# Filler transposes added between the stages of the TensorE prologue

A Trainium2 kernel in raw Bass, reviewed for correctness before it was run.

## The reference

~~~python
import numpy as np
import jax
import jax.numpy as jnp
def _softmax(x, axis=-1):
    return jax.nn.softmax(x, axis=axis)
def _gelu(x):
    return jax.nn.gelu(x, approximate=True)
def _silu(x):
    return jax.nn.silu(x)
def _sigmoid(x):
    return jax.nn.sigmoid(x)
def _layernorm(x, axis=-1, eps=1e-05):
    m = jnp.mean(x, axis=axis, keepdims=True)
    v = jnp.var(x, axis=axis, keepdims=True)
    return (x - m) / jnp.sqrt(v + eps)
def _scatter_add(tgt, idx, src, axis=0):
    return tgt.at[idx].add(src)
def _segment_sum(src, seg, n):
    return jax.ops.segment_sum(src, seg, n)
kernel_name = 'mk_recurrent_d1_jaxref_r8_319757'
def setup_inputs(seed: int=0):
    np.random.seed(seed)
    _w = jnp.asarray
    def _L0_attn_setup():
        import jax, jax.numpy as jnp
        import numpy as np
        D_MODEL = 128
        N_SCALES = 2
        R_MIN, R_MAX = (0.9, 0.999)
        TH_MIN, TH_MAX = (0.01, 1.0)
        B, S, D_IN = (4, 512, 128)
        D_PER = D_MODEL // N_SCALES
        def _scan_op(q_i, q_j):
            a_i, b_i = q_i
            a_j, b_j = q_j
            return (a_i * a_j, a_j * b_i + b_j)
        key = jax.random.key(seed)
        ks = jax.random.split(key, 16)
        scale = 1.0 / np.sqrt(D_IN)
        inp = {'x': jax.random.normal(ks[0], (B, S, D_IN), jnp.float32)}
        k = 1
        for i in range(N_SCALES):
            inp[f'W_re{i}'] = jax.random.normal(ks[k], (D_IN, D_PER), jnp.float32) * scale
            k += 1
            inp[f'b_re{i}'] = jnp.zeros((D_PER,), jnp.float32)
            inp[f'W_im{i}'] = jax.random.normal(ks[k], (D_IN, D_PER), jnp.float32) * scale
            k += 1
            inp[f'b_im{i}'] = jnp.zeros((D_PER,), jnp.float32)
        inp['W_gate'] = jax.random.normal(ks[k], (D_MODEL, D_MODEL), jnp.float32) * (1.0 / np.sqrt(D_MODEL))
        inp['b_gate'] = jnp.zeros((D_MODEL,), jnp.float32)
        return inp
    _L0_attn_in = _L0_attn_setup()
    def _L0_ffn_setup():
        import jax, jax.numpy as jnp
        import numpy as np
        B, T, D = (1, 128, 128)
        E, S, H = (8, 2, 512)
        key = jax.random.key(seed)
        kx, kg, k1, k2, k3 = jax.random.split(key, 5)
        X = jax.random.normal(kx, (B, T, D), jnp.float32)
        Wg = jax.random.normal(kg, (D, E), jnp.float32) * 0.02
        bg = jnp.zeros((E,), jnp.float32)
        W1 = jax.random.normal(k1, (E, D, H), jnp.float32) * 0.02
        W3 = jax.random.normal(k3, (E, D, H), jnp.float32) * 0.02
        W2 = jax.random.normal(k2, (E, H, D), jnp.float32) * 0.02
        return {'X': X, 'Wg': Wg, 'bg': bg, 'W1': W1, 'W2': W2, 'W3': W3}
    _L0_ffn_in = _L0_ffn_setup()
    _d = {'L0_attn_x': _L0_attn_in['x'], 'L0_attn_W_re0': _L0_attn_in['W_re0'], 'L0_attn_b_re0': _L0_attn_in['b_re0'], 'L0_attn_W_im0': _L0_attn_in['W_im0'], 'L0_attn_b_im0': _L0_attn_in['b_im0'], 'L0_attn_W_re1': _L0_attn_in['W_re1'], 'L0_attn_b_re1': _L0_attn_in['b_re1'], 'L0_attn_W_im1': _L0_attn_in['W_im1'], 'L0_attn_b_im1': _L0_attn_in['b_im1'], 'L0_attn_W_gate': _L0_attn_in['W_gate'], 'L0_attn_b_gate': _L0_attn_in['b_gate'], 'L0_ffn_Wg': _L0_ffn_in['Wg'], 'L0_ffn_bg': _L0_ffn_in['bg'], 'L0_ffn_W1': _L0_ffn_in['W1'], 'L0_ffn_W2': _L0_ffn_in['W2'], 'L0_ffn_W3': _L0_ffn_in['W3']}
    _x0 = _d['L0_attn_x']
    _d['L0_attn_x'] = jax.random.normal(jax.random.fold_in(jax.random.key(seed), 1), (16, 256, 128), dtype=_x0.dtype)
    del _x0
    return _d
def reference(L0_attn_x, L0_attn_W_re0, L0_attn_b_re0, L0_attn_W_im0, L0_attn_b_im0, L0_attn_W_re1, L0_attn_b_re1, L0_attn_W_im1, L0_attn_b_im1, L0_attn_W_gate, L0_attn_b_gate, L0_ffn_Wg, L0_ffn_bg, L0_ffn_W1, L0_ffn_W2, L0_ffn_W3):
    def _L0_attn_ref(x, W_re0, b_re0, W_im0, b_im0, W_re1, b_re1, W_im1, b_im1, W_gate, b_gate):
        import jax, jax.numpy as jnp
        import numpy as np
        D_MODEL = 128
        N_SCALES = 2
        R_MIN, R_MAX = (0.9, 0.999)
        TH_MIN, TH_MAX = (0.01, 1.0)
        B, S, D_IN = (4, 512, 128)
        D_PER = D_MODEL // N_SCALES
        def _scan_op(q_i, q_j):
            a_i, b_i = q_i
            a_j, b_j = q_j
            return (a_i * a_j, a_j * b_i + b_j)
        r_vals = np.linspace(R_MAX, R_MIN, N_SCALES)
        th_vals = np.linspace(TH_MIN, TH_MAX, N_SCALES)
        Ws = [(W_re0, b_re0, W_im0, b_im0), (W_re1, b_re1, W_im1, b_im1)]
        h_scales = []
        for i in range(N_SCALES):
            r = float(r_vals[i])
            theta = float(th_vals[i])
            a_c = np.complex64(r * np.exp(1j * theta))
            W_re, b_re, W_im, b_im = Ws[i]
            b = (x @ W_re + b_re + 1j * (x @ W_im + b_im)).astype(jnp.complex64) * (1.0 - r)
            a = jnp.full(b.shape, a_c, dtype=jnp.complex64)
            _, h = jax.lax.associative_scan(_scan_op, (a, b), axis=1)
            h_scales.append(h.real)
        h = jnp.concatenate(h_scales, axis=-1)
        gate = jax.nn.sigmoid(h @ W_gate + b_gate)
        return gate * h
    def _L0_ffn_ref(X, Wg, bg, W1, W2, W3):
        import jax, jax.numpy as jnp
        import numpy as np
        B, T, D = (1, 128, 128)
        E, S, H = (8, 2, 512)
        logits = jnp.einsum('btd,de->bte', X, Wg) + bg
        topv, topi = jax.lax.top_k(logits, S)
        w = jax.nn.softmax(topv, axis=-1)
        xs = X[:, :, None, :] * w[..., None]
        out = X
        for e in range(E):
            h = jax.nn.silu(jnp.einsum('btsd,dh->btsh', xs, W1[e])) * jnp.einsum('btsd,dh->btsh', xs, W3[e])
            y = jnp.einsum('btsh,hd->btsd', h, W2[e])
            mask = (topi == e)[..., None]
            out = out + jnp.where(mask, y, 0.0).sum(axis=2)
        return out
    x = L0_attn_x
    xn = _layernorm(x, axis=-1)
    s = _L0_attn_ref(xn, L0_attn_W_re0, L0_attn_b_re0, L0_attn_W_im0, L0_attn_b_im0, L0_attn_W_re1, L0_attn_b_re1, L0_attn_W_im1, L0_attn_b_im1, L0_attn_W_gate, L0_attn_b_gate)
    g = _silu(_L0_ffn_ref(xn, L0_ffn_Wg, L0_ffn_bg, L0_ffn_W1, L0_ffn_W2, L0_ffn_W3))
    x = x + s * g
    return x
_drawn_inputs = setup_inputs
def setup_inputs(seed=0):
    import zlib
    import numpy as np
    out = dict(_drawn_inputs(seed))
    spreads = {'L0_attn_b_re0': (0.0, 0.8),
     'L0_attn_b_im0': (0.0, 0.8),
     'L0_attn_b_re1': (0.0, 0.8),
     'L0_attn_b_im1': (0.0, 0.8),
     'L0_attn_b_gate': (0.0, 0.8),
     'L0_ffn_bg': (0.0, 0.8)}
    factors = {'L0_attn_W_re0': 8.0,
     'L0_attn_W_im0': 8.0,
     'L0_attn_W_gate': 8.0,
     'L0_ffn_Wg': 8.0,
     'L0_ffn_W1': 8.0,
     'L0_ffn_W2': 8.0,
     'L0_ffn_W3': 8.0}
    for name, (base, spread) in spreads.items():
        noise = np.random.default_rng([zlib.crc32(name.encode()), seed]).standard_normal(out[name].shape)
        drawn = base * np.exp(spread * noise) if base else spread * noise
        out[name] = jnp.asarray(drawn.astype(out[name].dtype))
    for name, factor in factors.items():
        out[name] = (out[name] * factor).astype(out[name].dtype)
    return out
~~~

## The kernel before

This version passed the check below.

Parts that the change does not touch are left out, as marked.

~~~python
from contextlib import ExitStack
import numpy as np
import concourse.bass as bass
import concourse.mybir as mybir
F32 = mybir.dt.float32
F32R = mybir.dt.float32r
BF16 = mybir.dt.bfloat16
I32 = mybir.dt.int32
U32 = mybir.dt.uint32
ALU = mybir.AluOpType
ACT = mybir.ActivationFunctionType
X = mybir.AxisListType.X
P = 128
B, S, D = 16, 256, 128
TOK = B * S
NT = TOK // P
E, K, HID = 8, 2, 512
NC = HID // P
SC = 2
DP = D // SC
UW = 2 * SC * DP
GT = 8
NG = NT // GT
GB = GT // 2
HT4 = GT // 2
ROWS = K * GT
ROW = D + 1
REG = TOK + 2 * P
IDLE = E * REG
CT = 4
CHUNKS = NT // CT
EC = 3 * NC
EW = EC * P
DUMP = K * TOK
EPS = 1e-5
LOWEST = -3.0e38
R_VALS = np.linspace(0.999, 0.9, SC)
TH_VALS = np.linspace(0.01, 1.0, SC)
MOST = K * TOK // P + E - 1
SURE = [-(-(K * GT * P * (g + 1) - E * (P - 1)) // P) for g in range(NG - 1)]
FULL = [min(n, 34) for n in SURE]
PAIRS, REST = (MOST - FULL[-1] - (E - 1)) // 2, E
PHASE = [b - a for a, b in zip([0] + FULL, FULL)] + [PAIRS, REST]
WIDTH = [1] * (NG - 1) + [2, 1]
OPENS = [sum(PHASE[:g]) for g in range(NG + 1)]
UNITS = [w for n, w in zip(PHASE, WIDTH) for _ in range(n)]
J = len(UNITS)
TILE = [sum(UNITS[:j]) for j in range(J)]
TILES = sum(UNITS)
TURN, YB = 12, 8
FIRST_PAIR, WEIGHTS = OPENS[NG - 1], 3
def phase_of(j):
    return max(g for g in range(NG + 1) if OPENS[g] <= j)
def mixing_tables():
    blocks = np.zeros((P, SC, 2, 2, P), np.float64)
    sums = np.zeros((2, SC, S), np.float64)
    lag = np.arange(P)[None, :] - np.arange(P)[:, None]
    for i in range(SC):
        a = complex(np.complex64(float(R_VALS[i]) * np.exp(1j * float(TH_VALS[i]))))
        powers = float(np.float32(1.0 - float(R_VALS[i]))) * np.exp(np.log(a) * np.arange(S))
        for part, f in enumerate((powers.real, -powers.imag)):
            blocks[:, i, part, 0] = np.where(lag >= 0, f[np.maximum(lag, 0)], 0.0)
            blocks[:, i, part, 1] = f[lag + P]
            sums[part, i] = np.cumsum(f)
    return blocks.reshape(P, -1).astype(np.float32), sums.reshape(2, -1).astype(np.float32)
STEPS = {
    0: (("turn", 0),), 1: (("gate", 0),), 2: (("back", 0),), 3: (("project", 1, 0),), 4: (("project", 1, 2),),
    5: (("tokens", 2, 0),), 6: (("mix", 1, 0), ("tokens", 2, 1)), 7: (("logits", 2), ("mix", 1, 1)),
    9: (("turn", 1),), 10: (("places", 2), ("gate", 1)), 11: (("back", 1),), 12: (("count", 2),),
    13: (("project", 2, 0),), 14: (("project", 2, 2),), 15: (("mix", 2, 0),), 16: (("tokens", 3, 0),),
    17: (("mix", 2, 1), ("tokens", 3, 1)), 18: (("logits", 3),), 20: (("turn", 2),), 21: (("places", 3), ("gate", 2)),
    22: (("back", 2),), 23: (("count", 3),), 24: (("project", 3, 0),), 25: (("project", 3, 2),),
    27: (("mix", 3, 0),), 28: (("mix", 3, 1),), 30: (("turn", 3),), 31: (("gate", 3),), 32: (("back", 3),),
}
STATS_AT = {2: 0, 3: 10}
NORM_AT = {2: 4, 3: 14}
ROUTE_AT = {2: 8, 3: 19}
ROWS_AT = {2: 11, 3: 22}
SCATTER_AT = {2: 12, 3: 23}
PLAN_AT = {1: 3, 2: 14, 3: 25, 4: 31}
REST_AT = {0: 0, 1: 7, 2: 18, 3: 29}
ROWS_EACH, SCATTER_EACH, EACH = 2, 2, 2
HALF = ROWS // 2
ROUTE_STEPS, PLAN_STEPS, REST_STEPS = 20, 16, 6
CHOSEN, PAUSE = 17, 14
Y_EARLY = 3
WARM = 52
SPLIT, LAID = (0, 1, 2, 4, 3, 6), (5, 7)
PLACE = (0, 1, 2, 3, 0, 1, 2, 0)
X_LOAD_AT, XN_STORE_AT = {3: 8}, {2: 8, 3: 18}
TAIL_AT = {52: 0, 53: 1, 54: 2, 55: 3}
def steps_after(t):
    return STEPS.get(t, ())
def sent_down(j):
    if UNITS[j] == 1:
        return [j - 1] if j and UNITS[j - 1] == 2 else [j - 2] if j > 1 and UNITS[j - 2] == 1 else []
    return [j - 2, j - 1] if UNITS[j - 1] == 1 else [j - 1]
def build(nc, x, w_re0, b_re0, w_im0, b_im0, w_re1, b_re1, w_im1, b_im1, w_gate, b_gate,
          w_g, b_g, w1, w2, w3, mix, mix_sums, out):
    rows_dram = nc.dram_tensor("rows_dram", (IDLE + 2 * P, ROW), F32).ap()
    y_dram = nc.dram_tensor("y_dram", (K * TOK, D), F32).ap()
    xn_dram = nc.dram_tensor("xn_dram", (TOK, D), F32).ap()
    x_tiles = x.rearrange("b (h p) d -> p (b h) d", p=P)
    out_tiles = out.rearrange("b (h p) d -> p (b h) d", p=P)
    xn_tiles = xn_dram.rearrange("(p n) d -> p n d", p=P)
    y_tiles = y_dram.rearrange("(s p n) d -> p s n d", p=P, s=K)
    w_proj, b_proj = (w_re0, w_im0, w_re1, w_im1), (b_re0, b_im0, b_re1, b_im1)
    ctx = ExitStack()
    with ctx:
        def sb(name, shape, dt):
            return ctx.enter_context(nc.sbuf_tensor(name, shape, dt))
        def sem(name):
            return ctx.enter_context(nc.semaphore(name))
        ew = sb("ew", [P, E * EC, 2, P], F32R)
        pair = ew[:].rearrange("p c s d -> p (c s d)")[:, 0:K * NT * D].bitcast(F32).rearrange(
            "p (s n d) -> p s n d", s=K, d=D)
        stage = sb("stage", [P, 2 * EW], F32)
        silu = stage[:, 0:2 * HID].rearrange("p (k w) -> p k w", k=2)
        hid = stage[:, 2 * HID:4 * HID].rearrange("p (k w) -> p k w", k=2)
        y = stage[:, 4 * HID:6 * HID].rearrange("p (k d) -> p k d", d=D)
        pair_sum = stage[:, 0:4 * HID].rearrange("p (k w) -> p k w", w=HID)
        silu2 = stage[:, 4 * HID:6 * HID].rearrange("p (k w) -> p k w", w=HID)
        WB = 4
        gated = sb("gated", [P, NT, D], F32)
        early = sb("early", [P, NT, D], F32)
        x_in_sb, h, x_all = early[:, 2 * GT:3 * GT], early[:, 3 * GT:4 * GT], early[:]
        xn = [early[:, GT * k:GT * (k + 1)] for k in range(2)]
        x_of = [x_in_sb, xn[1], x_in_sb, x_in_sb]
        u = sb("u", [P, 2, GT, UW], F32R)
        u_hi, u_lo = u[:, 0], u[:, 1]
        ht_hi, ht_lo = (u[:, s, 0:HT4].rearrange("p (h i) d -> p h (i d)", h=2) for s in range(2))
        xn_all = u[:].rearrange("p s i d -> p (s i d)").bitcast(F32).rearrange("p (n d) -> p n d", d=D)
        tanh_t = gated[:].rearrange("p (n i) d -> p n (i d)", i=HT4)
        ident = sb("ident", [P, P], F32)
        minus_r = sb("minus_r", [P, P], F32R)
        ones_bf = sb("ones_bf", [P, P], BF16)
        before = sb("before", [P, P], BF16)
        first_key = sb("first_key", [P, E], F32)
        region = sb("region", [P, E], F32)
        keep_sum = sb("keep_sum", [P, E, GT + 1], F32)
        half_power = sb("half_power", [P, GT], F32)
        pad_row = sb("pad_row", [P, ROW], F32)
        PW = UW + E
        proj_hi, proj_lo = sb("proj_hi", [P, UW], F32R), sb("proj_lo", [P, UW], F32R)
        route_hi_lo = sb("route_hi_lo", [P, 2 * E], F32R)
        gate_hi, gate_lo = sb("gate_hi", [P, D], F32R), sb("gate_lo", [P, D], F32R)
        gbias, g_bias = sb("gbias", [P, 1], F32), sb("g_bias", [P, E], F32)
        mix_hi_lo = sb("mix", [P, 2, SC * 4 * P], F32R)
        mix_hi, mix_lo = mix_hi_lo[:, 0], mix_hi_lo[:, 1]
        h_bias = sb("h_bias", [P, 2, D], F32)
        tables = gated[:].rearrange("p i d -> p (i d)")
        ew_raw = [stage[:, 0:EW], stage[:, EW:2 * EW], tables[:, NT * D - EW:],
                  early[:, 2 * GT:4 * GT].rearrange("p i d -> p (i d)")[:, 0:EW]]
        ones, tables = tables[:, 0:P], tables[:, P:]
        mix_raw, tables = tables[:, 0:SC * 4 * P], tables[:, SC * 4 * P:]
        proj_raw, tables = tables[:, 0:PW], tables[:, PW:]
        gate_raw, tables = tables[:, 0:D], tables[:, D:]
        sums, tables = tables[0:2, 0:SC * S], tables[:, SC * S:]
        pbias, gbias_raw = tables[0:2, 0:D], tables[:, D:D + 1]
        stats = sb("stats", [P, GT, 6], F32)
        moments = sb("moments", [P, 2, GT, 2], F32)
        var_eps, rstd, nmr = (sb(n, [P, GT], F32) for n in ("var_eps", "rstd", "nmr"))
        xt_hi_lo = sb("xt", [P, 2, 2, HT4 * P], F32R)
        xt_hi, xt_lo = xt_hi_lo[:, 0], xt_hi_lo[:, 1]
        rows = sb("rows", [P, ROWS, ROW], F32)
        NW = 2 * NC * 2 * P
        standing = [u[:, s].rearrange("p i d -> p (i d)") for s in range(2)] + [
            mix_hi_lo[:].rearrange("p s d -> p (s d)")]
        slot_row = sb("slot_row", [P, 2, ROWS], U32)
        logits, logits2 = sb("logits", [P, GT, E], F32), sb("logits2", [P, GT, E], F32)
        key = sb("key", [P, 2, GT, E], F32)
        chosen = sb("chosen", [P, K, GT, E], F32)
        best, best_key = sb("best", [P, K, GT], F32), sb("best_key", [P, K, GT], F32)
        gap, turn_w = sb("gap", [P, GT], F32), sb("turn_w", [P, GT], F32)
        weight = sb("weight", [P, K, GT], F32)
        mask, prefix = sb("mask", [P, E, GT + 1], BF16), sb("prefix", [P, E, GT + 1], BF16)
        position = sb("position", [P, E, GT], F32)
        picked = sb("picked", [P, K, GT, E], F32)
        NMAX = max(PHASE)
        plan = sb("plan", [1, 2 * J + E], I32)
        steps = sb("steps", [1, NMAX], F32)
        count, avail, tile_end, jump, used, taken, hop = (
            sb(n, [1, E], F32) for n in ("count", "avail", "tile_end", "jump", "used", "taken", "hop"))
        base = sb("base", [1, 1], F32)
        padded, tiles_i, left_i, units_i = (sb(n, [1, E], I32) for n in ("padded", "tiles_i", "left_i", "units_i"))
        passed = sb("passed", [1, NMAX, E], F32)
        plan_f, plan_g = sb("plan_f", [1, 2, NMAX], F32), sb("plan_g", [1, NMAX], F32)
        row = sb("row", [P, TURN, ROW], F32)
        rt_hi, rt_lo = sb("row_t_hi", [P, 2 * P], F32R), sb("row_t_lo", [P, 2 * P], F32R)
        hid_t = sb("hid_t", [P, 4, HID], F32R)
        hid_t_lo = xt_hi_lo[:].rearrange("p s h d -> p (s h) d")
        banks = [ctx.enter_context(nc.psum_tensor(f"bank{i}", [P, 512], F32)) for i in range(8)]
        y_bank, rt_bank = banks[3], banks[4][:, 0:2 * P]
        xt_bank = [(banks[6], banks[0]), (banks[6], banks[7]), (banks[7], banks[7]), (banks[7], banks[7])]
        route_bank = [banks[4]] + [banks[7]] * (NG - 1)
        logits_at = [b[:, 0:2 * GT * E] for b in route_bank]
        pos_at = [b[:, 2 * GT * E:3 * GT * E] for b in route_bank]
        count_at = [b[:, 3 * GT * E:3 * GT * E + E] for b in route_bank]
        h_bank = ht_bank = gate_bank = banks[5:7]
        u_bank = [banks[0:4]] + [(banks[5], banks[6], banks[5], banks[6])] * (NG - 1)
        PAIRS = (2, 3, 0, 1)
        consts_in, proj_in, mix_in = sem("consts_in"), sem("proj_in"), sem("mix_in")
        filled, made = sem("filled"), sem("made")
        split_hi, split_lo = sem("split_hi"), sem("split_lo")
        mix_hi_done, mix_lo_done = sem("mix_hi_done"), sem("mix_lo_done")
        hb_ready, hb_done = sem("hb_ready"), sem("hb_done")
        x_first, x_in = sem("x_first"), [sem(f"x_in{k}") for k in range(2)]
        w_in = [sem(f"w_in{k}") for k in range(WB)]
        w_hi_done, w_lo_done = sem("w_hi_done"), sem("w_lo_done")
        w_hi_laid, lay_ready, w_laid = sem("w_hi_laid"), sem("lay_ready"), sem("w_laid")
        xn_out = [sem(f"xn_out{k}") for k in range(2)]
        stats_done, moments_done, var_done = sem("stats_done"), sem("moments_done"), sem("var_done")
        rstd_done, nmr_done = sem("rstd_done"), sem("nmr_done")
# ... lines 214 to 239 left out
        N_CONSTS = 8
        PARTS = len(TAIL_AT)
        PART = NT // PARTS
# ... lines 243 to 246 left out
        def turning(j):
            n = UNITS[:j].count(2) % 2
            return banks[2 * n], banks[2 - 2 * n]
        def bank_of(j, half):
            return turning(j)[0] if half else banks[1]
        def hidden(j, half):
            t = TILE[j] + half
# ... lines 254 to 374 left out
        def _(pool):
            pool.memset(ones, 1.0).then_inc(filled, 1)
            pool.memset(half_power[:], -0.5).then_inc(filled, 1)
            pool.wait_ge(filled, 2)
            pool.affine_select(out=ident[:], in_=ones, compare_op=ALU.is_equal, fill=0.0, base=0,
                               pattern=[[-1, P]], channel_multiplier=1).then_inc(made, 1)
            def inverse_deviation(q):
# ... lines 382 to 458 left out
        def _(act):
# ... lines 460 to 471 left out
            def weights_laid(e):
                for m in range(3):
                    act.wait_ge(lay_ready, 3 * LAID.index(e) + m + 1)
                    at = e * EC + m * NC
                    act.activation(ew[:, at:at + NC, 1], banks[m][:].rearrange("p (c d) -> p c d", c=NC),
                                   ACT.Copy).then_inc(w_laid, 1)
            def normed(q, half):
# ... lines 479 to 517 left out
            def other_tables_hi():
                act.wait_ge(consts_in, 16 * N_CONSTS)
                act.activation(gate_hi[:], gate_raw, ACT.Copy).then_inc(split_hi, 1)
                act.wait_ge(made, 1)
                act.activation(minus_r[:], ident[:], ACT.Copy, scale=-1.0).then_inc(split_hi, 1)
                act.wait_ge(mix_in, 16)
                act.activation(mix_hi, mix_raw, ACT.Copy).then_inc(mix_hi_done, 1)
                act.wait_ge(hb_ready, 1)
                act.activation(h_bias[:].rearrange("p t d -> p (t d)"), h_bank[0][:, 0:2 * D], ACT.Copy
                               ).then_inc(hb_done, 1)
            normed(0, 1)
            tokens_hi(0, 0)
# ... lines 530 to 560 left out
            def row_hi(j):
                n = UNITS[j] * P
                act.wait_ge(rt_ready, j + 1)
                act.activation(rt_hi[:, 0:n], rt_bank[:, 0:n], ACT.Copy).then_inc(rt_hi_done, 1)
            def silu_of(t, bank):
                act.wait_ge(a_ready, t + 1)
                if t >= 2:
                    act.wait_ge(hid_done, t - 1)
                act.activation(silu[:, t % 2], bank[:], ACT.Silu).then_inc(silu_done, 1)
            def hidden_hi(j):
                for half in range(UNITS[j]):
# ... lines 572 to 618 left out
            for c in range(CHUNKS):
                act.wait_ge(sum_ready, c + 1)
                if c >= 2:
                    act.wait_ge(prod_done, c - 1)
                act.activation(silu2[:, c % 2], banks[c][:], ACT.Silu).then_inc(silu2_done, 1)
        @block.vector
        def _(dve):
# ... lines 626 to 664 left out
            def h_out(q, tb):
                if q == 0 and tb == 0:
                    dve.wait_ge(hb_done, 1)
                dve.wait_ge(h_ready, q * 2 + tb + 1)
                if q and tb == 0:
# ... lines 670 to 912 left out
            def row_lo(j):
                n = UNITS[j] * P
                dve.wait_ge(rt_hi_done, j + 1)
                dve.tensor_tensor(rt_lo[:, 0:n], rt_bank[:, 0:n], rt_hi[:, 0:n].bitcast(F32), ALU.subtract
                                  ).then_inc(rt_lo_done, 1)
            def multiplied(t, bank, to):
                dve.wait_ge(silu_done, t + 1)
                dve.wait_ge(c_ready, t + 1)
                dve.tensor_tensor(to, bank[:], silu[:, t % 2], ALU.mult).then_inc(hid_done, 1)
            def hidden_lo(j):
                for half in range(UNITS[j]):
# ... lines 924 to 937 left out
            for j in range(J):
# ... lines 939 to 946 left out
                        hidden_lo(j - 1)
                    small_step(t, 1)
                    for step in steps_after(t):
                        after_step(*step)
                    small_step(t, 2)
                    small_step(t, 3)
                    spread(t + 1)
                    multiplied(t + 1, bank_of(j, 1), bank_of(j, 1)[:])
                    small_step(t + 1, 0)
                    row_lo(j + 1)
                    small_step(t + 1, 1)
                    if alone:
                        results(j - 2)
                    hidden_lo(j)
                else:
                    multiplied(t, banks[1], hid[:, t % 2])
                    small_step(t, 0)
                    if j + 1 < J:
                        row_lo(j + 1)
                    small_step(t, 1)
                    if alone:
                        hidden_lo(j - 1)
                t += UNITS[j] - 1
                small_step(t, 2)
                for d in sent_down(j)[alone and UNITS[j] == 2:]:
                    results(d)
                small_step(t, 3)
            hidden_lo(J - 1)
            results(J - 2)
            results(J - 1)
            def pair_added(c):
                dve.wait_ge(pair_in[c], 16)
                dve.tensor_tensor(pair_sum[:, c // 2], chunk_of(pair[:, 0], c), chunk_of(pair[:, 1], c), ALU.add
                                  ).then_inc(pair_sum_done, 1)
            dve.wait_ge(tail_in, 32 * PARTS)
            for c in range(CHUNKS):
                if c % 2 == 0:
                    pair_added(c + 1)
                dve.wait_ge(silu2_done, c + 1)
                dve.scalar_tensor_tensor(out=chunk_of(gated, c), in0=silu2[:, c % 2], scalar=0.5,
                                         in1=chunk_of(gated, c), op0=ALU.mult, op1=ALU.mult).then_inc(prod_done, 1)
                dve.wait_ge(prod_done, c + 1)
                dve.tensor_tensor(chunk_of(gated, c), chunk_of(gated, c), chunk_of(x_all, c), ALU.add
                                  ).then_inc(res_done, 1)
        @block.tensor
        def _(pe):
            def product(to, lhs, rhs, first=True, last=True):
                (a_hi, a_lo), (b_hi, b_lo) = lhs, rhs
                pe.matmul(to, a_hi, b_hi, start=first, stop=False, skip_group_check=True)
                pe.matmul(to, a_hi, b_lo, start=False, stop=False, skip_group_check=True)
                return pe.matmul(to, a_lo, b_hi, start=False, stop=last, skip_group_check=True)
            def tokens_t(q, half):
                pe.wait_ge(xn_done[half], HT4 * (q + 1))
                if q:
                    pe.wait_ge(xt_lo_done, 2 * q + (half if q > 1 else 0))
                if q > 1:
                    pe.wait_ge(idx_done, q)
                    pe.wait_ge(count_seen, q)
                for i in range(HT4):
                    t = pe.transpose(xt_bank[q][half][:, i * P:(i + 1) * P], xn[q % 2][:, half * HT4 + i], ident[:])
                t.then_inc(xt_ready, 1)
            def group_logits(q):
                if q == 0:
                    pe.wait_ge(split_lo, 1)
                pe.wait_ge(xt_lo_done, 2 * q + 2)
                for i in range(GT):
                    half, at = i // HT4, (i % HT4) * P
                    to = logits_at[q][:, 2 * i * E:2 * (i + 1) * E]
                    pe.matmul(to, xt_hi[:, half, at:at + P], route_hi_lo[:], start=True, stop=False,
                              skip_group_check=True)
                    mm = pe.matmul(to[:, 0:E], xt_lo[:, half, at:at + P], route_hi_lo[:, 0:E], start=False,
                                   stop=True, skip_group_check=True)
                mm.then_inc(logits_ready, 1)
            def places(q):
                pe.wait_ge(prefix_done, q + 1)
                to = pos_at[q].rearrange("p (e i) -> p e i", e=E)
                pe.matmul(to, before[:], mask[:, :, 1:GT + 1], start=True, stop=False, skip_group_check=True)
                pe.matmul(to, ones_bf[:], prefix[:, :, 0:GT], start=False, stop=True, skip_group_check=True
                          ).then_inc(pos_ready, 1)
            def count_rows(q):
                pe.wait_ge(carry_done, q + 1)
                pe.matmul(count_at[q], ones_bf[:], mask[:, :, 0], start=True, stop=True, skip_group_check=True
                          ).then_inc(count_ready, 1)
            def projection(q, first):
                if q == 0:
                    pe.wait_ge(split_lo, 2)
                for n in range(first, first + 2):
                    p = PAIRS[n]
                    if q and n < 2:
                        pe.wait_ge(gated_done, 2 * (q - 1) + n + 1)
                    elif q:
                        pe.wait_ge(u_lo_done, NC * q + n - 1)
                    for i in (2 * p, 2 * p + 1):
                        half, at = i // HT4, (i % HT4) * P
                        mm = product(u_bank[q][n][:, (i % 2) * UW:(i % 2 + 1) * UW],
                                     (xt_hi[:, half, at:at + P], xt_lo[:, half, at:at + P]),
                                     (proj_hi[:], proj_lo[:]))
                    mm.then_inc(u_ready, 1)
            def bias_of_h():
                pe.wait_ge(consts_in, 16 * N_CONSTS)
                for tb in range(2):
                    for i in range(SC):
                        mm = pe.matmul(h_bank[0][:, tb * D + i * DP:tb * D + (i + 1) * DP],
                                       sums[:, i * S + tb * P:i * S + (tb + 1) * P],
                                       pbias[:, i * DP:(i + 1) * DP], start=True, stop=True)
                mm.then_inc(hb_ready, 1)
            def mixing(q, tb):
                if q == 0 and tb == 0:
                    pe.wait_ge(mix_lo_done, 1)
                    pe.wait_ge(hb_done, 1)
                if q == 0 and tb == 1:
                    pe.wait_ge(xt_lo_done, 4)
                pe.wait_ge(u_lo_done, (q + 1) * NC)
                halves = [(0, 1), (1, 0)] if tb else [(0, 0)]
                for i in range(SC):
                    to = h_bank[tb][:].rearrange("p (b s c) -> p b s c", b=GB, s=SC)[:, :, i]
                    terms = [(src, blk, part) for src, blk in halves for part in range(2)]
                    for n, (src, blk, part) in enumerate(terms):
                        at = ((i * 2 + part) * 2 + blk) * P
                        col = (i * 2 + part) * DP
                        v = [t.rearrange("p (b t) c -> p t b c", t=2)[:, src, :, col:col + DP]
                             for t in (u_hi, u_lo)]
                        mm = product(to, (mix_hi[:, at:at + P], mix_lo[:, at:at + P]), v,
                                     n == 0, n == len(terms) - 1)
                mm.then_inc(h_ready, 1)
            def h_t(q):
                pe.wait_ge(h_done, q * 2 + 2)
                for half in range(2):
                    for i in range(HT4):
                        t = pe.transpose(ht_bank[half][:, i * P:(i + 1) * P], h[:, half * HT4 + i], ident[:])
                    t.then_inc(ht_ready, 1)
            def gate(q):
                if q == 0:
                    pe.wait_ge(split_lo, 4)
                for half in range(2):
                    pe.wait_ge(ht_lo_done, q * 2 + half + 1)
                    product(gate_bank[half][:], (gate_hi[:], gate_lo[:]), (ht_hi[:, half], ht_lo[:, half])
                            ).then_inc(gate_ready, 1)
            def tanh_back(q):
                for half in range(2):
                    pe.wait_ge(tanh_done, q * 2 + half + 1)
                    for i in range(HT4):
                        t = pe.transpose(gate_bank[half][:, i * P:(i + 1) * P],
                                         tanh_t[:, 2 * q + half, i * P:(i + 1) * P], ident[:])
                    t.then_inc(tanh_ready, 1)
            def step(name, q, *part):
                if name == "tokens":
                    tokens_t(q, *part)
                elif name == "logits":
                    group_logits(q)
                elif name == "places":
                    places(q)
                elif name == "count":
                    count_rows(q)
                elif name == "project":
                    projection(q, *part)
                elif name == "mix":
                    mixing(q, *part)
                elif name == "turn":
                    h_t(q)
                elif name == "gate":
                    gate(q)
                elif name == "back":
                    tanh_back(q)
            def low_parts(e):
                n = LAID.index(e)
                pe.wait_ge(w_hi_laid, n + 1)
                if n == 0:
                    pe.wait_ge(u_lo_done, NC)
                    pe.wait_ge(split_hi, 4)
                else:
                    pe.wait_ge(w_laid, 3 * n)
                for m in range(3):
                    pe.matmul(banks[m][:], ident[:], ew_raw[PLACE[e]][:, m * HID:(m + 1) * HID], start=True, stop=False,
                              skip_group_check=True)
                    at = e * EC + m * NC
                    pe.matmul(banks[m][:].rearrange("p (c d) -> p c d", c=NC), minus_r[:], ew[:, at:at + NC, 0],
                              start=False, stop=True, skip_group_check=True).then_inc(lay_ready, 1)
            pe.wait_ge(made, 1)
            for n in range(WARM):
                pe.transpose(banks[3][:, 0:P], ident[:], ident[:])
            tokens_t(0, 0)
            tokens_t(0, 1)
            bias_of_h()
            group_logits(0)
            projection(0, 0)
            pe.wait_ge(made, 9)
            places(0)
            count_rows(0)
            projection(0, 2)
            tokens_t(1, 0)
            tokens_t(1, 1)
            group_logits(1)
            mixing(0, 0)
            mixing(0, 1)
            places(1)
            low_parts(5)
            count_rows(1)
            low_parts(7)
            def transpose_row(j):
                pe.wait_ge(row_in[TILE[j] % TURN], 16 * row_turn(j) + 16)
                if j:
                    pe.wait_ge(rt_lo_done, j)
                else:
                    pe.wait_ge(count_seen, 1)
                for i in range(UNITS[j]):
                    mm = pe.transpose(rt_bank[:, i * P:(i + 1) * P], row[:, TILE[j] % TURN + i, 0:D], ident[:])
                mm.then_inc(rt_ready, 1)
            def chunks(col, c):
                w = flat[:, bass.ds(col + 2 * c * P, 2 * NC * P)].rearrange("p (c s d) -> p c s d", s=2, d=P)
                return w[:, :, 0], w[:, :, 1]
            def second_bank_free(j):
                if j and UNITS[j - 1] == 1:
                    pe.wait_ge(hid_done, TILE[j])
                elif j:
                    pe.wait_ge(hidt_lo_done, TILE[j] - 1)
            def up(j, col):
                a_bank = turning(j)[0]
                if j:
                    pe.wait_ge(silu_done, TILE[j])
                for c, bank, ready in ((0, a_bank, a_ready), (NC, banks[1], c_ready)):
                    if c:
                        second_bank_free(j)
                    hi, lo = chunks(col, c)
                    to = bank[:].rearrange("p (c d) -> p c d", c=NC)
                    pe.matmul(to, rt_hi[:, 0:P], hi, start=True, stop=False)
                    pe.matmul(to, rt_lo[:, 0:P], hi, start=False, stop=False)
                    pe.matmul(to, rt_hi[:, 0:P], lo, start=False, stop=True).then_inc(ready, 1)
            def up_turned(w, first, bank):
                for i in range(2):
                    hi, lo = (w[:, (2 * (first + i) + s) * P:(2 * (first + i) + s + 1) * P] for s in range(2))
                    to = bank[:, i * 2 * P:(i + 1) * 2 * P]
                    pe.matmul(to, hi, rt_hi[:], start=True, stop=False, skip_group_check=True)
                    pe.matmul(to, hi, rt_lo[:], start=False, stop=False, skip_group_check=True)
                    mm = pe.matmul(to, lo, rt_hi[:], start=False, stop=True, skip_group_check=True)
                return mm
            def up_half(j, half):
                t, p = TILE[j], j - FIRST_PAIR
                w = standing[p % WEIGHTS]
                first, third = turning(j)
                if half == 0:
                    pe.wait_ge(standing_in[p % WEIGHTS], p // WEIGHTS * 16 + 16)
                    pe.wait_ge(silu_done, t)
                    up_turned(w, 0, first).then_inc(a_ready, 1)
                    second_bank_free(j)
                    up_turned(w, NC, banks[1]).then_inc(c_ready, 1)
                else:
                    pe.wait_ge(hidt_lo_done, t)
                    up_turned(w, 2, third).then_inc(a_ready, 1)
                    pe.wait_ge(silu_done, t + 1)
                    up_turned(w, NC + 2, first).then_inc(c_ready, 1)
            def transpose_hidden(j):
                t, bank = TILE[j], turning(j)[1]
                pe.wait_ge(hid_done, t + 1)
                pe.wait_ge(hidt_lo_done, t)
                for c in range(NC):
                    mm = pe.transpose(bank[:, c * P:(c + 1) * P], hid[:, t % 2, c * P:(c + 1) * P], ident[:])
                mm.then_inc(hidt_ready, 1)
            def down(j, col):
                n = UNITS[j]
                pe.wait_ge(hidt_lo_done, TILE[j] + n)
                if j:
                    pe.wait_ge(y_done, j)
                w = [flat[:, bass.ds(col + 2 * (2 * NC + c) * P, 2 * P)] for c in range(NC)]
                for i in range(n):
                    to = y_bank[:, i * 2 * D:(i + 1) * 2 * D]
                    for c in range(NC):
                        hi, lo = hidden(j, c // 2 if n == 2 else 0)
                        at = (c % 2 * 2 + i if n == 2 else c) * P
                        pe.matmul(to, hi[:, at:at + P], w[c], start=(c == 0), stop=False, skip_group_check=True)
                        mm = pe.matmul(to[:, 0:D], lo[:, at:at + P], w[c][:, 0:D], start=False,
                                       stop=(c == NC - 1), skip_group_check=True)
                mm.then_inc(y_ready, 1)
            pe.wait_ge(u_lo_done, NC)
            transpose_row(0)
            pe.wait_ge(w_lo_done, E - len(LAID))
            pe.wait_ge(w_laid, 3 * len(LAID))
            columns = []
            def column(j):
                columns.extend(loaded(mybir.EngineType.PE, J + j, 1, (E - 1) * 2 * EW))
            for j in range(J):
                t, alone, follows = TILE[j], j and UNITS[j - 1] == 1, j + 1 < J and j + 1 not in OPENS
                if j in OPENS:
                    pe.wait_ge(planned, 2 * (phase_of(j) + 1) + (phase_of(j) >= NG - 1))
                    column(j)
                pe.wait_ge(rt_lo_done, j + 1)
                if UNITS[j] == 2:
                    up_half(j, 0)
                    if alone:
                        transpose_hidden(j - 1)
                    for s in steps_after(t):
                        step(*s)
                    up_half(j, 1)
                    t += 1
                else:
                    up(j, columns[j])
                if follows:
                    column(j + 1)
                    transpose_row(j + 1)
                if UNITS[j] == 1 and alone:
                    transpose_hidden(j - 1)
                for d in sent_down(j):
                    down(d, columns[d])
                if j + 1 in OPENS:
                    transpose_row(j + 1)
                for s in steps_after(t):
                    step(*s)
            transpose_hidden(J - 1)
            down(J - 2, columns[J - 2])
            down(J - 1, columns[J - 1])
            def lay(values, c, first=False, last=False):
                return pe.matmul(banks[c][:], ident[:], values, start=first, stop=last, skip_group_check=True)
            pe.wait_ge(y_done, J)
            pe.wait_ge(gated_done, 2 * NG)
            pe.wait_ge(tail_in, 32 * PARTS)
            for c in range(CHUNKS):
                lay(chunk_of(xn_all, c), c, first=True)
            for c in range(CHUNKS):
                if c % 2:
                    pe.wait_ge(pair_sum_done, c // 2 + 1)
                    lay(pair_sum[:, c // 2], c, last=True).then_inc(sum_ready, 1)
                else:
                    pe.wait_ge(pair_in[c], 16)
                    lay(chunk_of(pair[:, 0], c), c)
                    lay(chunk_of(pair[:, 1], c), c, last=True).then_inc(sum_ready, 1)
_INS = ["L0_attn_x", "L0_attn_W_re0", "L0_attn_b_re0", "L0_attn_W_im0", "L0_attn_b_im0", "L0_attn_W_re1",
        "L0_attn_b_re1", "L0_attn_W_im1", "L0_attn_b_im1", "L0_attn_W_gate", "L0_attn_b_gate", "L0_ffn_Wg",
        "L0_ffn_bg", "L0_ffn_W1", "L0_ffn_W2", "L0_ffn_W3"]
def kernel(**inputs):
# ... lines 1276 to 1281 left out
    args = [nc.dram_tensor(name, a.shape, mybir.dt.from_np(a.dtype), kind="ExternalInput").ap()
            for name, a in arrays.items()]
    args.append(nc.dram_tensor("out", (B, S, D), F32, kind="ExternalOutput").ap())
# ... lines 1285 to 1288 left out
~~~

## The change

The prologue of the TensorE program waits several times on DMAs and on splits done by other engines, and a long idle stretch puts the PE clock back to half rate. The change turns the existing warm-up loop into a helper, `busy(n, bank)`, and calls it five more times between prologue stages. Each call transposes `ident` into a PSUM bank that holds no live data at that point. Banks 3 and 5 serve as scratch, and one early wait on `hb_done` releases bank 5 for it.

~~~diff
--- before.py
+++ after.py
@@ -84,8 +84,9 @@
 ROUTE_STEPS, PLAN_STEPS, REST_STEPS = 20, 16, 6
 CHOSEN, PAUSE = 17, 14
 Y_EARLY = 3
 WARM = 52
+BUSY = (9, 14, 12, 22, 30)
 SPLIT, LAID = (0, 1, 2, 4, 3, 6), (5, 7)
 PLACE = (0, 1, 2, 3, 0, 1, 2, 0)
 X_LOAD_AT, XN_STORE_AT = {3: 8}, {2: 8, 3: 18}
 TAIL_AT = {52: 0, 53: 1, 54: 2, 55: 3}
@@ -1068,8 +1069,11 @@
                              for t in (u_hi, u_lo)]
                         mm = product(to, (mix_hi[:, at:at + P], mix_lo[:, at:at + P]), v,
                                      n == 0, n == len(terms) - 1)
                 mm.then_inc(h_ready, 1)
+            def busy(n, bank):
+                for _ in range(n):
+                    pe.transpose(bank[:, 0:P], ident[:], ident[:])
             def h_t(q):
                 pe.wait_ge(h_done, q * 2 + 2)
                 for half in range(2):
                     for i in range(HT4):
@@ -1122,27 +1126,32 @@
                     at = e * EC + m * NC
                     pe.matmul(banks[m][:].rearrange("p (c d) -> p c d", c=NC), minus_r[:], ew[:, at:at + NC, 0],
                               start=False, stop=True, skip_group_check=True).then_inc(lay_ready, 1)
             pe.wait_ge(made, 1)
-            for n in range(WARM):
-                pe.transpose(banks[3][:, 0:P], ident[:], ident[:])
+            busy(WARM, banks[3])
             tokens_t(0, 0)
             tokens_t(0, 1)
+            busy(BUSY[0], banks[3])
             bias_of_h()
             group_logits(0)
             projection(0, 0)
+            busy(BUSY[1], banks[3])
             pe.wait_ge(made, 9)
             places(0)
             count_rows(0)
             projection(0, 2)
             tokens_t(1, 0)
             tokens_t(1, 1)
+            pe.wait_ge(hb_done, 1)
+            busy(BUSY[2], banks[5])
             group_logits(1)
+            busy(BUSY[3], banks[5])
             mixing(0, 0)
             mixing(0, 1)
             places(1)
             low_parts(5)
             count_rows(1)
+            busy(BUSY[4], banks[3])
             low_parts(7)
             def transpose_row(j):
                 pe.wait_ge(row_in[TILE[j] % TURN], 16 * row_turn(j) + 16)
                 if j:
~~~

## The check

The check is the build for the chip, then a run in the instruction-level simulator with its race detector on. The run must end, and the outputs must be finite and agree with the reference within bounds. The ways it can end:

A. it passes
B. a data race: two accesses to the same memory (SBUF, PSUM or DRAM) that nothing orders, a PSUM bank conflict among them
C. a semaphore race: a wait that different increments can meet, or an increment or clear that is not ordered with a wait and can change what the wait sees
D. deadlock or hang: instructions wait on each other for ever, whether the build finds the cycle, the simulator stops, or the run times out
E. NaN or inf turns up in an output or on the way
F. wrong values: finite, but they differ from the reference by more than the check allows
G. a read of memory that was never written or still holds another tile's data, or an access out of bounds
H. the build refuses the kernel: no space, an operand or instruction that the hardware rules do not allow, or a check of the builder such as low-precision accumulation
I. the chip stops the program with an error

## The review, before the run

The change adds 9 + 14 + 12 + 22 + 30 = 87 transposes and one wait, all on TensorE. No semaphore is incremented by the new code, so every existing count is unchanged. The risks are overwriting a live PSUM bank, colliding with a reader, or closing a cycle through the new wait.

**Bank 3, first and second call.** Bank 3 is `u_bank[0][3]` and later `y_bank`. Its first real writer is `projection(0, 2)`, after both calls. `projection(0, 0)` writes banks 0 and 1, `group_logits(0)` writes bank 4, and `bias_of_h` writes bank 5. The old warm-up loop already wrote bank 3. The later products open with `start=True`, so old bits and data do not leak into the sums.

**Bank 3, last call.** `projection(0, 2)` filled bank 3, ScalarE and VectorE split it into `u_hi` and `u_lo`, and the 30 transposes then overwrite it. `mixing(0, 0)` runs earlier in PE order and executes `pe.wait_ge(u_lo_done, (q + 1) * NC)`, which is 4 for q = 0. There are four banks of two tiles each, so 4 means all are split, and each low part needs its high part first. `low_parts(5)` repeats the wait. The laid weights use only banks 0 to 2, so ScalarE's reads for expert 5 are in other banks. The next writer of bank 3 is `down`, on the same engine, opening with `start=True`.

**Bank 5, third and fourth call.** This place deserves the least trust. Bank 5 is `h_bank[0]`; `bias_of_h` puts the bias there and ScalarE reads `h_bank[0][:, 0:2 * D]`. A transpose into `[:, 0:P]` before that copy would corrupt `h_bias` and collide in the bank. The new `pe.wait_ge(hb_done, 1)` precedes both calls, and the copy itself carries `.then_inc(hb_done, 1)`. The next user is `mixing(0, 0)`, whose first product for each scale has `start=True`. `u_bank[1]` reaches bank 5 only at trip 3 of the main loop. No other reader exists in between.

**Can the new wait deadlock?** PE used to wait for `hb_done` in `mixing(0, 0)`; it now waits before `group_logits(1)`. A cycle needs the ScalarE copy to depend on `logits_ready` reaching 2. `other_tables_hi` itself waits for `consts_in`, `made`, `mix_in` and `hb_ready`. The first three come from DMA or GpSimd and the last from `bias_of_h`, long past. The token transposes of group 1 and both halves of `projection(0, ...)` are also issued earlier. What remains is ScalarE's order in the omitted lines: routing work for group 1 placed before `other_tables_hi` would block. That is unlikely, because these tables feed `mixing(0, 0)`, which followed those logits directly.

**Semaphores.** `hb_done` has one increment and waits for 1 on PE and VectorE, so a second PE wait for 1 is not ambiguous. No clear is added.

**Operands and reads.** `pe.wait_ge(made, 1)` still precedes the first use of `ident`. The fp32 [128, 128] transpose has the same shape and form as the old warm-up.

**Accumulation groups.** None is open in bank 3 or 5 when a filler is issued: `bias_of_h` uses `start=True, stop=True`, and `projection` closes with `stop=last`. As the Trainium skill's "PSUM — Partial Sum Buffer" page has it, a start flag clears bits over one bank only, so groups elsewhere are untouched.

**Python.** `BUSY` has five entries, indices 0 to 4 are used, and `busy` is defined before its first call in the same function. Its loop variable `_` is local.

**Numerics.** No transposed filler value is ever read, so the outputs match the earlier version.

Chances: A 93%, B 2%, C 0.5%, D 3%, E 0.3%, F 0.5%, G 0.2%, H 0.4%, I 0.1%.

Forecast: A.

## The result

The version passed the check. It also gave the right result on a Trainium2 chip.

## An earlier try

An earlier version of this change failed with a data race:

~~~text
PsumBankConflict: PSUM bank conflict (core 0): DVE READ(bank4) and the earlier PE WRITE(bank4) both use PSUM bank 4, partitions 0-31, and nothing orders them: the earlier instruction is PE instruction #107 and engine DVE is only synchronized with PE instructions through #89. Two engines may not access one 2048-byte PSUM bank within the same 32-partition quadrant at the same time, reads included and whether or not their bytes overlap (here partitions 0-127 on PE and 0-127 on DVE): the bank is one single-ported RAM per partition and the hardware does not arbitrate. On trn2 the NEFF runs to completion and NRT reports TRAINIUM_NC_ERROR_TYPE_PSUM_COLLISION (NRT_EXEC_COMPLETED_WITH_ERR, code 1004), a colliding read can return corrupted data and a colliding Activation or DVE write is mostly dropped; measured for every pairing of a PE write, an Activation read or write and a DVE read or write in one block, clean across quadrants and across banks. Order the two with a semaphore wait, or put them on different banks. (neuron-cc's scheduler fences such pairs, in a pass concourse does not run; Tile serializes the accesses to each PSUM bank.)
[cut]
~~~

From that version to this one:

~~~diff
--- before.py
+++ after.py
@@ -1064,21 +1064,21 @@
                     terms = [(src, blk, part) for src, blk in halves for part in range(2)]
                     for n, (src, blk, part) in enumerate(terms):
                         at = ((i * 2 + part) * 2 + blk) * P
                         col = (i * 2 + part) * DP
                         v = [t.rearrange("p (b t) c -> p t b c", t=2)[:, src, :, col:col + DP]
                              for t in (u_hi, u_lo)]
                         mm = product(to, (mix_hi[:, at:at + P], mix_lo[:, at:at + P]), v,
                                      n == 0, n == len(terms) - 1)
                 mm.then_inc(h_ready, 1)
-            def busy(n):
+            def busy(n, bank):
                 for _ in range(n):
-                    pe.transpose(banks[4][:, 3 * P:4 * P], ident[:], ident[:])
+                    pe.transpose(bank[:, 0:P], ident[:], ident[:])
             def h_t(q):
                 pe.wait_ge(h_done, q * 2 + 2)
                 for half in range(2):
                     for i in range(HT4):
                         t = pe.transpose(ht_bank[half][:, i * P:(i + 1) * P], h[:, half * HT4 + i], ident[:])
                     t.then_inc(ht_ready, 1)
             def gate(q):
                 if q == 0:
                     pe.wait_ge(split_lo, 4)
@@ -1121,41 +1121,42 @@
                 else:
                     pe.wait_ge(w_laid, 3 * n)
                 for m in range(3):
                     pe.matmul(banks[m][:], ident[:], ew_raw[PLACE[e]][:, m * HID:(m + 1) * HID], start=True, stop=False,
                               skip_group_check=True)
                     at = e * EC + m * NC
                     pe.matmul(banks[m][:].rearrange("p (c d) -> p c d", c=NC), minus_r[:], ew[:, at:at + NC, 0],
                               start=False, stop=True, skip_group_check=True).then_inc(lay_ready, 1)
             pe.wait_ge(made, 1)
-            busy(WARM)
+            busy(WARM, banks[3])
             tokens_t(0, 0)
             tokens_t(0, 1)
-            busy(BUSY[0])
+            busy(BUSY[0], banks[3])
             bias_of_h()
             group_logits(0)
             projection(0, 0)
-            busy(BUSY[1])
+            busy(BUSY[1], banks[3])
             pe.wait_ge(made, 9)
             places(0)
             count_rows(0)
             projection(0, 2)
             tokens_t(1, 0)
             tokens_t(1, 1)
-            busy(BUSY[2])
+            pe.wait_ge(hb_done, 1)
+            busy(BUSY[2], banks[5])
             group_logits(1)
-            busy(BUSY[3])
+            busy(BUSY[3], banks[5])
             mixing(0, 0)
             mixing(0, 1)
             places(1)
             low_parts(5)
             count_rows(1)
-            busy(BUSY[4])
+            busy(BUSY[4], banks[3])
             low_parts(7)
             def transpose_row(j):
                 pe.wait_ge(row_in[TILE[j] % TURN], 16 * row_turn(j) + 16)
                 if j:
                     pe.wait_ge(rt_lo_done, j)
                 else:
                     pe.wait_ge(count_seen, 1)
                 for i in range(UNITS[j]):
                     mm = pe.transpose(rt_bank[:, i * P:(i + 1) * P], row[:, TILE[j] % TURN + i, 0:D], ident[:])
~~~

## Which parts matter

Each of these was run through the same check:

- the change without its part at lines 1139 to 1140 (from `group_logits(1)`) of the kernel before: passed the check

## Why

Apart from one wait, the change adds only PE writes whose results nobody uses. It needs each filler's bank to have no unordered access from another engine and no live data.

**What the earlier try shows.** It put every filler in `banks[4][:, 3 * P:4 * P]`. Those columns held no data, but bank 4 is also `route_bank[0]`, where group 0's logits, places and counts land, and the tool message shows VectorE reading it.

The tool reported `DVE READ(bank4) and the earlier PE WRITE(bank4) both use PSUM bank 4`, with DVE synchronized through PE instruction #89 and the write at #107. Take the same `BUSY` values and count only matmuls and transposes. 52 warm-up, 8 token transposes, 9 fillers, 4 bias matmuls and 16 logits matmuls make 89, which ends `group_logits(0)`. `projection(0, 0)` takes 90 to 101 and `busy(BUSY[1])` takes 102 to 115, so #107 is a filler. DVE knew the logits were finished but nothing held PE back. The message states that disjoint bytes do not help.

**Bank 3, first two calls.** In the printed PE order before `projection(0, 2)`, only the warm-up and these two fillers write `banks[3]`. `projection(0, 0)` uses banks 0 and 1, `group_logits(0)` bank 4, `bias_of_h` bank 5. Moving `busy(BUSY[1], banks[3])` to directly after `projection(0, 2)` could overwrite projected values before other engines have read them, since no printed wait would stand between (not run).

**Bank 5.** `bias_of_h` fills `h_bank[0]`, and ScalarE copies `h_bank[0][:, 0:2 * D]` with `.then_inc(hb_done, 1)`. The new `pe.wait_ge(hb_done, 1)` stands before both fillers. Without it, no printed line orders PE behind that copy until `mixing(0, 0)`. The likely outcome is a bank conflict or a spoiled `h_bias`, but this was not run and the omitted ScalarE order could happen to cover it. Afterwards `mixing(0, 0)` opens with `start=True`, and VectorE reads only after `h_ready`.

**Bank 3, last call.** `projection(0, 2)` put live values there. `mixing(0, 0)` earlier in PE order waits with `pe.wait_ge(u_lo_done, (q + 1) * NC)`, which is 4, and `low_parts(5)` repeats it. Placing this filler before `mixing(0, 0)` would lose that order (not run). The next writer is `down` on the same engine, with `start=(c == 0)`.

**The earlier wait.** The same wait already stood in `mixing(0, 0)`. It now comes ahead of `group_logits(1)`. A new cycle would need the `hb_done` copy to depend, directly or through another engine, on group 1's logits; the run ended, so there is none.

**The part left out.** Lines 1139 to 1140 are the place where `busy(BUSY[3], banks[5])` was inserted. The check passes without it, so correctness does not rest on that call. It says nothing about the other four.

The evidence does not settle whether the `hb_done` wait alone is necessary. It also does not show any gain in time.

## On a chip

The chip also gave the right result, so correctness is settled there for that run. Speed is open: the Trainium skill's page "TensorE: Matmul & The Clock Gate" says transpose-mode work does not count as PE activity in the same way, so whether these fillers keep the clock at full rate is not shown by anything above.

## The review in hindsight

The forecast was right. The deciding step was to treat banks 3 and 5 by whole bank and list, for each call that follows live data in its bank, the last reader on another engine and the wait that retires it. For bank 5 it found `hb_done` on the ScalarE copy itself. For the last bank 3 call it found `u_lo_done` reaching 4 inside `mixing(0, 0)`. The earlier try failed at exactly this kind of place, in bank 4.

The review also named one thing the printed lines could not close, ScalarE's order around `other_tables_hi`, and gave it a small chance instead of ignoring it.

One remark is incomplete: "`u_bank[1]` reaches bank 5 only at trip 3 of the main loop" passes over `("turn", 0)`, `("gate", 0)` and `("back", 0)` in `STEPS`, which use bank 5 sooner through `ht_bank` and `gate_bank`. All three come after `mixing(0, 0)` in PE order, so the conclusion stands.

## What to carry to other kernels

When work with no consumer is added on TensorE, check its output bank as a whole against every reader and writer on other engines, and against any accumulation group still open there. Spare columns in a bank that VectorE is reading are not free space, as the earlier try's bank 4 conflict shows. For each place the filler stands, name the wait that retires the last earlier access to that bank by another engine. If a wait is moved earlier to provide it, check that its producer does not depend on PE work that now comes after it.
